# A change to a kernel

A Trainium2 kernel in raw Bass. Each change is traced through the code before it is run; then its result is given, and at the end why.

## The inputs

From the reference program:

~~~python
kernel_name = 'mk_gnn_ffn_d2_gnn_r8_9b8248'
~~~

The reference program's inputs, by name, type and shape:

~~~text
x: float32 [6250, 256]
src: int32 [100000]
dst: int32 [100000]
edge_attr_128: float32 [100000, 128]
L0_gnn_W: float32 [256, 8, 32]
L0_gnn_att_src: float32 [8, 32]
L0_gnn_att_dst: float32 [8, 32]
L0_gnn_bias: float32 [256]
L0_ffn_gamma: float32 [256]
L0_ffn_beta: float32 [256]
L0_ffn_Wr: float32 [256, 8]
L0_ffn_br: float32 [8]
L0_ffn_W1: float32 [8, 256, 512]
L0_ffn_b1: float32 [8, 512]
L0_ffn_W2: float32 [8, 512, 256]
L0_ffn_b2: float32 [8, 256]
L1_gnn_W_edge: float32 [128, 256]
L1_gnn_b_edge: float32 [256]
L1_gnn_W1: float32 [256, 256]
L1_gnn_b1: float32 [256]
L1_gnn_W2: float32 [256, 256]
L1_gnn_b2: float32 [256]
L1_gnn_eps: float32 []
L1_gnn_gamma: float32 [256]
L1_gnn_beta: float32 [256]
L1_ffn_router_w1: float32 [256, 128]
L1_ffn_router_b1: float32 [128]
L1_ffn_router_w2: float32 [128, 6]
L1_ffn_router_b2: float32 [6]
L1_ffn_expert_w1: float32 [6, 256, 256]
L1_ffn_expert_b1: float32 [6, 256]
L1_ffn_expert_w2: float32 [6, 256, 256]
L1_ffn_expert_b2: float32 [6, 256]
L1_ffn_expert_w3: float32 [6, 256, 256]
L1_ffn_expert_b3: float32 [6, 256]
~~~

## The kernel

This version passes the check below. Parts that the changes do not touch are left out, as marked.

~~~python
import concourse.bass as bass
from concourse import mybir
from contextlib import ExitStack
fp32 = mybir.dt.float32
bf16 = mybir.dt.bfloat16
i32 = mybir.dt.int32
u32 = mybir.dt.uint32
ALU = mybir.AluOpType
ACT = mybir.ActivationFunctionType
AX = mybir.AxisListType
P = 128
N = 6250
D = 256
KD = D // P
E = 100000
HEADS = 8
HD = D // HEADS
# ... lines 18 to 24 left out
CB = 8
# ... lines 26 to 34 left out
HC = CB // 2
# ... lines 36 to 38 left out
GN = GT * P
PARTS = 3
GN_BITS = GN.bit_length() - 1
RT = 7
# ... lines 43 to 45 left out
HW = HD + 1
MSG = HEADS * HW
SC = 2 * CB
# ... lines 49 to 59 left out
def gather_semaphore(nc, mem, name):
    return mem.top.enter_context(nc.semaphore(name))
# ... lines 62 to 67 left out
    mem.used = []
# ... lines 69 to 74 left out
    before = eng.snap(further + body)
# ... lines 76 to 78 left out
def phase_load(nc, mem, a):
    with ExitStack() as ctx:
        sem = lambda n: new_semaphore(nc, mem, ctx, n)
        zeroed, made, loaded = sem("ld_zeroed"), sem("ld_made"), sem("ld_loaded")
# ... lines 83 to 121 left out
def phase_edges(nc, mem, a):
    with ExitStack() as ctx:
        sb = lambda n, s, d=fp32: ctx.enter_context(nc.sbuf_tensor(n, s, d))
        sem = lambda n: new_semaphore(nc, mem, ctx, n)
# ... lines 126 to 162 left out
        def _(sp):
# ... lines 164 to 175 left out
            sp.dma_start(raw_next[0:rows, CQ - 1, :],
                         a["dst"][whole + 1:whole + 1 + rows * P].rearrange("(p e) -> p e", e=P)).then_inc(loaded, 16)
            sp.dma_start(raw_next[rows:rows + 1, CQ - 1, 0:E % P - 1],
                         a["dst"][whole + 1 + rows * P:E].unsqueeze(0)).then_inc(loaded, 16)
            sp.wait_ge(step, 6)
            sp.dma_start(mem.reset_flat[0:1].unsqueeze(0), first_reset[:, :]).then_inc(stored, 16)
# ... lines 182 to 190 left out
            sp.dma_start(flat[:, :, :], mem.range_flat[:, :].unsqueeze(0)).then_inc(back, 16)
# ... lines 192 to 198 left out
            sp.dma_start(mem.flags[:, :, :].rearrange("o k w -> o (k w)"),
                         mem.flags_flat[:, :].rearrange("k w -> (k w)").unsqueeze(0)).then_inc(flags_in, 16)
        @block.vector
        def _(dve):
# ... lines 203 to 212 left out
            nc.vector.tensor_scalar(real_min[:, :, :], dstf[:, :, :], 0.0, float(NT * P), ALU.is_lt, ALU.mult).then_inc(step, 1)
# ... lines 214 to 223 left out
            nc.vector.tensor_tensor(falls[:, :, :], falls[:, :, :], real_next[:, :, :], ALU.mult).then_inc(next_step, 1)
            nc.vector.tensor_scalar(reset[:, :, :], reset[:, :, :], -BIG, None, ALU.mult).then_inc(step, 1)
# ... lines 226 to 230 left out
            nc.vector.tensor_scalar(mem.general_steps[:, :], unsorted[:, :], float(NB), None, ALU.mult).then_inc(next_step, 1)
# ... lines 232 to 240 left out
            for src, dst in ((srcf, mem.src_idx), (dstf, mem.dst_e)):
                for q in range(CQ):
# ... lines 243 to 245 left out
                    nc.vector.tensor_copy(dst[:, q * P:q * P + w], ps[:, n_tr % 2, 0:w]).then_inc(ev, 1)
# ... lines 247 to 264 left out
            nc.vector.tensor_scalar(in_order[:, :], unsorted[:, :], -1.0, 1.0, ALU.mult, ALU.add).then_inc(ends_step, 1)
# ... lines 266 to 270 left out
            for h in range(2):
                at = slice(h * HEADS // 2, (h + 1) * HEADS // 2)
                nc.vector.tensor_copy(chain[:, 0, at, 1:SC], any_end[:, 0, 0:SC - 1].unsqueeze(1)
                                      .to_broadcast([NS, HEADS // 2, SC - 1])).then_inc(ends_step, 1)
                nc.vector.tensor_copy(chain[:, 1, at, 1:SC], any_end[:, 1, SC - 1:0:-1].unsqueeze(1)
                                      .to_broadcast([NS, HEADS // 2, SC - 1])).then_inc(ends_step, 1)
# ... lines 277 to 279 left out
            nc.vector.tensor_scalar(mem.flags[:, :, 2], mem.flags[:, :, 2], in_order[:, 0:1], None, ALU.mult).then_inc(ends_step, 1)
# ... lines 281 to 297 left out
def layernorm_stats(nc, mem, name, src, first=None):
    with ExitStack() as ctx:
        sb = lambda n, s: ctx.enter_context(nc.sbuf_tensor(f"{name}_{n}", s, fp32))
        sem = lambda n: new_semaphore(nc, mem, ctx, f"{name}_{n}")
# ... lines 302 to 309 left out
        def _(dve):
# ... lines 311 to 319 left out
            nc.vector.tensor_scalar(mem.mean[:, :], total[:, :], 0.5, None, ALU.mult).then_inc(step, 1)
            nc.vector.scalar_tensor_tensor(diff[:, :], diff[:, :], 0.25, diff[:, :],
                                           op0=ALU.mult, op1=ALU.mult).then_inc(step, 1)
            dve.wait_ge(step, NT + 5)
            nc.vector.scalar_tensor_tensor(var[:, :], m2[:, :], 1.0 / D, diff[:, :],
                                           op0=ALU.mult, op1=ALU.add).then_inc(step, 1)
# ... lines 326 to 334 left out
def phase_project(nc, mem, a):
    WN = MSG + HEADS
    with ExitStack() as ctx:
        sb = lambda n, s: ctx.enter_context(nc.sbuf_tensor(f"pj_{n}", s, fp32))
        sem = lambda n: new_semaphore(nc, mem, ctx, f"pj_{n}")
# ... lines 340 to 346 left out
        ps_t = ctx.enter_context(nc.psum_tensor("pj_pst", [P, KD, GN], fp32))
# ... lines 348 to 350 left out
        h_done, h_taken, a_taken, cleared = sem("h_done"), sem("h_taken"), sem("a_taken"), sem("cleared")
# ... lines 352 to 355 left out
        def _(pool):
            pool.memset(mem.acc[:, :, :], 0.0).then_inc(cleared, 1)
            pool.wait_ge(cleared, 1)
# ... lines 359 to 364 left out
        def _(sp):
            for k in range(KD):
                sp.dma_start(Wh(k)[:, :, 0:HD], a["L0_gnn_W"][k * P:(k + 1) * P, :, :]).then_inc(w_in, 16)
# ... lines 368 to 380 left out
        def _(dve):
            dve.wait_ge(w_in, 64)
            for k in range(KD):
                for w in range(2):
                    nc.vector.tensor_tensor(prod[:, k, w, :].rearrange("p (h d) -> p h d", d=HD), Wh(k)[:, :, 0:HD],
                                            att[:, w, :].rearrange("p (h d) -> p h d", d=HD), ALU.mult).then_inc(prods, 1)
# ... lines 387 to 391 left out
            def apply(g, s, i, nt):
                dve.wait_ge(tr_done, g + 1)
                for j in range(nt):
                    t = g * GT + j
                    nc.vector.tensor_scalar(xs[:, s, j, :], tile_at(mem.X, t), col(mem.mean, t), col(mem.rstd, t),
                                            ALU.subtract, ALU.mult).then_inc(xs_ready, 1)
# ... lines 398 to 426 left out
        def _(act):
            act.sem_inc(h_taken, 2)
            act.sem_inc(hs_free, 2)
            def group(g, s, i, nt):
# ... lines 431 to 434 left out
                for j in range(nt):
                    t = g * GT + j
                    act.wait_ge(h_done, t + 1)
                    nc.scalar.activation(hs[:, s, j, :], ps_h[:, j % 2, 0:WN], ACT.Copy).then_inc(h_taken, 1)
# ... lines 439 to 460 left out
def phase_node_scores(nc, mem):
    with ExitStack() as ctx:
        sb = lambda n, s, d=fp32: ctx.enter_context(nc.sbuf_tensor(f"ns_{n}", s, d))
        sem = lambda n: new_semaphore(nc, mem, ctx, f"ns_{n}")
        both = sb("both", [P, NT, 2 * HEADS])
# ... lines 466 to 491 left out
        def _(dve):
            nc.vector.memset(best_src[:, :, :], -BIG).then_inc(start, 1)
            dve.wait_ge(start, 1)
            def body(b):
                first, count, before = pairs_loop(dve, mem, b)
                for j in range(CB):
                    c = b * CB + j
                    nc.vector.tensor_copy(ends[:, 0, :], cols(mem.src_idx, c, 1).to_broadcast([P, P])).then_inc(ends_ready, 1)
                    nc.vector.tensor_copy(ends[:, 1, :], cols(mem.dst_e, c, 1).to_broadcast([P, P])).then_inc(ends_ready, 1)
# ... lines 501 to 515 left out
                    with dve.Fori(0, count) as r:
                        q, t = before * CB + count * j + r, tile_of(first, r)
# ... lines 518 to 521 left out
                        nc.vector.tensor_scalar(outside[:, :], inside[:, :], BIG, -BIG, ALU.mult, ALU.add).then_inc(step, 1)
                        dve.wait_ge(step, q * STEPS + 2)
                        nc.vector.tensor_tensor(cand[:, :, :], rows[:, :, :],
                                                outside[:, :].unsqueeze(1).to_broadcast([P, HEADS, P]), ALU.add).then_inc(step, 1)
# ... lines 526 to 535 left out
            nc.vector.scalar_tensor_tensor(limit, limit, NEG_SLOPE, limit, op0=ALU.mult, op1=ALU.max).then_inc(split, 1)
            dve.wait_ge(split, 3)
            left = both[:, :, :]
            for k in range(PARTS):
                part = mem.parts[:, :, k * 2 * HEADS:(k + 1) * 2 * HEADS]
                nc.vector.tensor_copy(part, left).then_inc(split, 1)
                dve.wait_ge(split, 2 * k + 4)
                if k < PARTS - 1:
                    nc.vector.tensor_tensor(rest[:, k, :, :], left, part, ALU.subtract).then_inc(split, 1)
# ... lines 545 to 547 left out
        def _(pe):
            def body(b):
                for j in range(CB):
                    c = b * CB + j
# ... lines 552 to 564 left out
def phase_attention(nc, mem, acc):
    LEAD = 3
    with ExitStack() as ctx:
        sb = lambda n, s, d=fp32: ctx.enter_context(nc.sbuf_tensor(f"at_{n}", s, d))
        sem = lambda n: new_semaphore(nc, mem, ctx, f"at_{n}")
        msg = mem.room[:, :].rearrange("p (s c f) -> p s c f", s=SLOTS, c=SC)
        member = [sb(f"member{k}", [P, CB, P]) for k in range(3)]
        member_t = sb("member_t", [P, RING_T * EB], bf16)
        dst_row = sb("dst_row", [P, 2, EB])
        zeros = sb("zeros", [P, CB * PT], bf16)
# ... lines 575 to 577 left out
        score, shift, above = sb("score", [P, HEADS, SC]), sb("shift", [P, HEADS, SC]), sb("above", [P, HEADS, SC])
        run_f, run_b, run_to, run_max = (sb(n, [P, P]) for n in ("run_f", "run_b", "run_to", "run_max"))
        carry_row, carry_col = sb("carry_row", [1, 2, HEADS, SC]), sb("carry_col", [P, 2])
        bound = sb("bound", [1, 2, HEADS])
        early, fall, scale, scale_1 = (sb(n, [1, HEADS]) for n in ("early", "fall", "scale", "scale_1"))
        ps_a = ctx.enter_context(nc.psum_tensor("at_ps", [P, 3, 512], fp32))
# ... lines 584 to 590 stand in the diff
        shifted, weighted, msg_done = sem("shifted"), sem("weighted"), sem("msg_done")
        scale_in, scale_ready, scale_spread, rescaled = sem("scale_in"), sem("scale_ready"), sem("scale_spread"), sem("rescaled")
        first_ready, first_read, first_summed, first_out = \
            sem("first_ready"), sem("first_read"), sem("first_summed"), sem("first_out")
        more_ready, more_read, more_summed, more_out = sem("more_ready"), sem("more_read"), sem("more_summed"), sem("more_out")
        slot_read = sem("slot_read")
        landed = [gather_semaphore(nc, mem, "at_landed" + str(s)) for s in range(SLOTS)]
        reset_in = [sem(f"reset_in{s}") for s in range(2)]
        chain_in = [sem(f"chain_in{s}") for s in range(2)]
        dst_in = [sem(f"dst_in{s}") for s in range(2)]
# ... lines 601 to 606 stand in the diff
        def heads_first(tile, h0):
            return tile[:, :, h0:h0 + HEADS].rearrange("p c h -> p h c")
        def weight_col(s):
            return msg[:, s, :, :].rearrange("p c (h w) -> p h c w", w=HW)[:, :, :, HD]
# ... lines 611 to 619 left out
        def has(n, k):
            return not isinstance(k, int) or k + n < NS
# ... lines 622 to 626 left out
        def _(sp):
            for k in range(NS):
# ... lines 629 to 641 left out
                sp.dma_start(chain_reset[:, k % 2, :], mem.chain_flat[k, :].unsqueeze(0)).then_inc(chain_in[k % 2], 16)
# ... lines 643 to 653 left out
        @block.vector
        def _(dve):
            dve.sem_inc(spread, RING_T)
            dve.sem_inc(first_read, 2)
            dve.sem_inc(more_read, 1)
# ... lines 659 to 666 stand in the diff
            def mark_t(k, s, i):
                for p in range(2):
                    b = 2 * k + p
                    first, count, before = pairs_loop(dve, mem, b)
# ... lines 671 to 676 left out
            def take_spread(k, s):
                for p in range(2):
                    ins = nc.vector.tensor_reduce(of_dst[:, s % 2, p * CB:(p + 1) * CB, :],
                                                  ps_s[:, p, 0:CB * PT].rearrange("p (c k h) -> p c h k", c=CB, k=PARTS),
                                                  AX.X, ALU.add)
                ins.then_inc(taken, 1)
            def scores(k, s, i):
                dve.wait_ge(landed[s], 16 * SC * (i + 1))
                dve.wait_ge(taken, k + 1)
                if not isinstance(k, int) or k > 0:
# ... lines 687 to 690 left out
                nc.vector.scalar_tensor_tensor(score[:, :, :], score[:, :, :], NEG_SLOPE, score[:, :, :],
                                               op0=ALU.mult, op1=ALU.max).then_inc(scored, 1)
# ... lines 693 to 705 left out
            def flag(k, w):
                return mem.flags[0:1, k, w:w + 1] if isinstance(k, int) else \
                    mem.flags[0:1, bass.ds(k, 1), w:w + 1].rearrange("o k w -> o (k w)")
            def carry_over(k, s, i):
# ... lines 710 to 715 left out
                nc.vector.tensor_scalar(fall[:, :], fall[:, :], 0.0, flag(k, 2), ALU.min, ALU.mult).then_inc(chained, 1)
                nc.vector.scalar_tensor_tensor(bound[:, 0, :], carry_row[:, 0, :, SC - 1], flag(k, 0), edge_of[0],
                                               op0=ALU.add, op1=ALU.max).then_inc(chained, 1)
            def scan_edges(k, s, i):
                dve.wait_ge(carry_in, k + 1)
                nc.vector.tensor_tensor_scan(run_to[:, :], resets[:, s % 2, 0, :], turn, carry_col[:, 0:1],
                                             ALU.add, ALU.max).then_inc(scanned, 1)
                dve.wait_ge(scanned, 4 * k + 3)
                nc.vector.tensor_tensor_scan(run_max[:, ::-1], resets[:, s % 2, 1, ::-1], run_to[:, ::-1], carry_col[:, 1:2],
# ... lines 725 to 730 stand in the diff
                nc.vector.tensor_tensor(shift[:, :, :], score[:, :, :], above[:, :, :], ALU.subtract).then_inc(shifted, 1)
            def scale_less_one(k):
                dve.wait_ge(scale_in, k + 1)
                nc.vector.tensor_scalar(scale_1[:, :], scale[:, :], 1.0, None, ALU.subtract).then_inc(scale_ready, 1)
# ... lines 735 to 755 stand in the diff
                with dve.If(count > 1):
                    with dve.Fori(1, count) as r:
                        dve.wait_ge(more_read, further + r)
                        mark(member[2], 2 * k + p, tile_of(first, r)).then_inc(more_ready, 1)
# ... lines 760 to 772 left out
            def body(k, s, i):
# ... lines 774 to 776 left out
                pairs0 = mark_first(k, 0)
# ... lines 778 to 782 left out
                pairs1 = mark_first(k, 1)
                weigh(k, s, 1)
                if has(1, k):
                    scan_step(*nxt)
                    carry_over(*nxt)
                rescale(k, pairs0)
                weigh(k, s, 2)
# ... lines 790 to 800 stand in the diff
        @block.tensor
        def _(pe):
            pe.wait_ge(made, 2)
            def spread_scores(k, s, i, free=None):
                for p in range(2):
                    b = 2 * k + p
                    if p == 0:
                        pe.wait_ge(taken, k)
                    ins = nc.tensor.matmul(ps_s[:, p, 0:CB * PT], zeros[:, 0:P], zeros[:, :],
                                           start=True, stop=False, skip_group_check=True)
# ... lines 811 to 813 left out
                    with pe.Fori(0, count) as r:
                        q, t = before + r, tile_of(first, r)
                        pe.wait_ge(marked, q + 1)
                        for j in range(CB):
# ... lines 818 to 823 left out
            def cross_chunks(k):
                pe.wait_ge(scanned, 4 * k + 2)
                nc.tensor.matmul(ps_c[0:1, 0:VW], run_f[:, P - 1:P], mem.perm[:, 0, :], start=True, stop=False, skip_group_check=True)
                nc.tensor.matmul(ps_c[0:1, VW:2 * VW], run_b[:, 0:1], mem.perm[:, 1, :], start=True, stop=False, skip_group_check=True)
                heads = ps_c[0:1, 0:2 * VW].rearrange("p (w v) -> p w v", v=VW)[:, :, 0:P]\
# ... lines 829 to 831 left out
            def carry_columns(k):
                pe.wait_ge(chained, CHAINED * k + 2)
                for w in range(2):
                    ins = nc.tensor.matmul(ps_t[:, 2 * P + w:2 * P + w + 1], carry_row[:, w, :, :].rearrange("p h c -> p (h c)"),
                                           mem.ones[0:1, 0:1], start=True, stop=True)
                ins.then_inc(carried, 1)
            def turn_max(k):
                pe.wait_ge(scanned, 4 * k + 4)
                nc.tensor.transpose(turn_back, run_max[:, :], mem.ident[:, :]).then_inc(turned_back, 1)
# ... lines 841 to 847 stand in the diff
                    ins = nc.tensor.matmul(ps_a[:, which, 0:MSG], member[which][:, j, :], msg[:, s, c, :], start=(j == 0), stop=False)
                return ins
            def first_half(k, s, p, half):
# ... lines 851 to 856 stand in the diff
                    ins.then_inc(first_read, 1)
            def add_so_far(which, t):
                return nc.tensor.matmul(ps_a[:, which, 0:MSG], mem.ident[:, :], tile_at(acc, t), start=False, stop=True)
            def further_tiles(k, s, p, pairs):
# ... lines 861 to 876 left out
            def body(k, s, i):
                if has(1, k):
                    turn_scores(k + 1)
                pairs0 = body_pairs(pe, mem, 2 * k)
                pairs1 = body_pairs(pe, mem, 2 * k + 1)
# ... lines 882 to 889 left out
                add_so_far(0, pairs0[0]).then_inc(first_summed, 1)
# ... lines 891 to 895 left out
                add_so_far(1, pairs1[0]).then_inc(first_summed, 1)
                further_tiles(k, s, 0, pairs0)
                further_tiles(k, s, 1, pairs1)
                if has(LEAD, k):
                    spread_scores(*later(LEAD, k, s, i), slot_read)
# ... lines 901 to 906 stand in the diff
                act.wait_ge(carried, k + 1)
                nc.scalar.activation(carry_col[:, :], ps_t[:, 2 * P:2 * P + 2], ACT.Copy).then_inc(carry_in, 1)
            def scale_of(k):
                act.wait_ge(chained, CHAINED * k + 5)
# ... lines 911 to 916 stand in the diff
                nc.scalar.activation(tile_at(acc, t), ps_a[:, p, 0:MSG], ACT.Copy).then_inc(first_out, 1)
            def copy_further(k, pairs):
                first, count, _, further = pairs
                with act.If(count > 1):
                    with act.Fori(1, count) as r:
                        act.wait_ge(more_summed, further + r)
                        nc.scalar.activation(tile_at(acc, tile_of(first, r)), ps_a[:, 2, 0:MSG], ACT.Copy).then_inc(more_out, 1)
# ... lines 924 to 926 left out
            def body(k, s, i):
                pairs0 = body_pairs(act, mem, 2 * k)
                pairs1 = body_pairs(act, mem, 2 * k + 1)
# ... lines 930 to 932 left out
                copy_first(k, 0, pairs0[0])
                if has(1, k):
                    weights(k + 1, (s + 1) % SLOTS)
                copy_first(k, 1, pairs1[0])
                copy_further(k, pairs0)
                copy_further(k, pairs1)
            steps(act, body)
def phase_attention_out(nc, mem, a, acc):
    TC = 7
    with ExitStack() as ctx:
        sb = lambda n, s: ctx.enter_context(nc.sbuf_tensor(f"ao_{n}", s, fp32))
        sem = lambda n: new_semaphore(nc, mem, ctx, f"ao_{n}")
# ... lines 945 to 950 left out
        heads = acc[:, :, :].rearrange("p t (h w) -> p t h w", w=HW)
# ... lines 952 to 963 left out
        def _(dve):
            nc.vector.memset(mem.X[:, FULL_T, :], 0.0).then_inc(tail_zero, 1)
            nc.vector.tensor_scalar(den[:, :, :], heads[:, :, :, HD], 1e-16, None, ALU.add).then_inc(step, 1)
# ... lines 967 to 970 left out
            def scale(n):
                t = n * TC
                nc.vector.tensor_tensor(msg[:, n % 2, :, :].rearrange("p t (h d) -> p t h d", d=HD),
                                        heads[:, t:t + TC, :, 0:HD],
                                        den[:, t:t + TC, :].unsqueeze(3).to_broadcast([P, TC, HEADS, HD]),
                                        ALU.mult).then_inc(scaled, 1)
            scale(0)
            for n in range(NT // TC):
                t = n * TC
                part = msg[:, n % 2, :, :]
                dve.wait_ge(scaled, n + 1)
                nc.vector.tensor_tensor(part, part, bias[:, :].unsqueeze(1).to_broadcast([P, TC, D]), ALU.add).then_inc(biased, 1)
# ... lines 983 to 993 left out
def phase_normalize(nc, mem, name, src, dst, bias_ap=None, table=None):
    UN = 7
    with ExitStack() as ctx:
        sb = lambda n, s: ctx.enter_context(nc.sbuf_tensor(f"{name}_{n}", s, fp32))
        sem = lambda n: new_semaphore(nc, mem, ctx, f"{name}_{n}")
# ... lines 999 to 1003 left out
        if table is not None:
            @block.sync
            def _(sp):
                sp.dma_start(bias[:, :], bias_ap.partition_broadcast(P)).then_inc(bias_in, 16)
                for t in range(0, NT, UN):
                    sp.wait_ge(done, NT + t + UN)
                    sp.dma_start(table[t * P:(t + UN) * P, :].rearrange("(t p) f -> p t f", p=P),
                                 dst[:, t:t + UN, 0:D]).then_inc(stored, 16)
                sp.wait_ge(stored, 16 * (NT // UN))
        @block.vector
        def _(dve):
            with dve.Fori(0, NT // UN) as i:
                for j in range(UN):
                    t = i * UN + j
                    nc.vector.tensor_scalar(tile_at(dst, t, D), tile_at(src, t), col(mem.mean, t), col(mem.rstd, t),
                                            ALU.subtract, ALU.mult).then_inc(done, 1)
            dve.wait_ge(done, NT)
            if table is not None:
                dve.wait_ge(bias_in, 16)
                with dve.Fori(0, NT // UN) as i:
                    for j in range(UN):
                        t = i * UN + j
                        nc.vector.tensor_tensor(tile_at(dst, t, D), tile_at(dst, t, D), bias[:, :], ALU.add).then_inc(done, 1)
# ... lines 1027 to 1029 left out
def phase_route(nc, mem, a, m, src):
    NE, BUFS = m.experts, 3
    with ExitStack() as ctx:
        sb = lambda n, s, d=fp32: ctx.enter_context(nc.sbuf_tensor(f"{m.name}r_{n}", s, d))
        pb = lambda n, s: ctx.enter_context(nc.psum_tensor(f"{m.name}r_{n}", s, fp32))
        sem = lambda n: new_semaphore(nc, mem, ctx, f"{m.name}r_{n}")
# ... lines 1036 to 1041 left out
        part = lambda n: sb(n, [P, RT, NE])
# ... lines 1043 to 1048 left out
        before = sb("before", [P, P])
# ... lines 1050 to 1054 left out
        ps_t = pb("pst", [P, 2, KD, GN])
        ps_rh = pb("psrh", [P, GN])
        ps_l = pb("psl", [P, 2, 512])
        ps_c = pb("psc", [P, 512])
        w_in, made, xs_ready, tr_done, xt_ready = sem("w_in"), sem("made"), sem("xs_ready"), sem("tr_done"), sem("xt_ready")
# ... lines 1060 to 1068 left out
        def _(sp):
            sp.dma_start(br[:, :], a[m.router_bias].unsqueeze(0)).then_inc(w_in, 16)
            if m.router_hidden:
                sp.dma_start(wr1[:, :, :], a["L1_ffn_router_w1"].rearrange("(k p) h -> p k h", p=P)).then_inc(w_in, 16)
                sp.dma_start(br1[:, :], a["L1_ffn_router_b1"].unsqueeze(1), allow_slow_non_contiguous=True).then_inc(w_in, 16)
# ... lines 1074 to 1087 left out
        def _(pool):
            pool.iota(number[:, :, :], pattern=[[0, RT], [1, NE]], base=-NE, channel_multiplier=0,
                      allow_small_or_imprecise_dtypes=True).then_inc(made, 1)
            pool.iota(region[:, :, :], pattern=[[0, RT], [REGION, NE]], base=0, channel_multiplier=0,
                      allow_small_or_imprecise_dtypes=True).then_inc(made, 1)
            pool.memset(before[:, :], 1.0).then_inc(made, 1)
            pool.memset(keep[:, :, :], 1.0).then_inc(made, 1)
            pool.wait_ge(made, 4)
            pool.affine_select(out=before[:, :], in_=before[:, :], compare_op=ALU.is_ge, fill=0.0,
                               base=-1, pattern=[[1, P]], channel_multiplier=-1).then_inc(made, 1)
            pool.memset(keep[:, :, 0], 0.0).then_inc(made, 1)
            pool.memset(chosen[:, :, :], 0.0).then_inc(made, 1)
            pool.memset(pad[:, :, :], 0.0).then_inc(made, 1)
            pool.iota(pad_id[:, :], pattern=[[2, GT]], base=2 * NT * P, channel_multiplier=2 * GT,
                      allow_small_or_imprecise_dtypes=True).then_inc(made, 1)
            pool.wait_ge(made, 9)
            pool.tensor_copy(pad[:, :, D], pad_id[:, :]).then_inc(made, 1)
# ... lines 1105 to 1115 left out
        def _(dve):
# ... lines 1117 to 1123 left out
            def apply(n):
# ... lines 1125 to 1127 left out
                for j in range(RT):
                    t = n * RT + j
                    v.tensor_scalar(xs[:, s, j, 0:D], tile_at(src, t, D), col(mem.mean, t), col(mem.rstd, t),
                                    ALU.subtract, ALU.mult).then_inc(xs_ready, 1)
            def choose(n):
# ... lines 1133 to 1155 left out
                v.tensor_tensor_scan(so_far[:, :, :].rearrange("p e t -> p (e t)"), keep[:, :, :].rearrange("p e t -> p (e t)"),
                                     chosen[:, :, :].rearrange("p e t -> p (e t)"), 0.0, ALU.mult, ALU.add).then_inc(sel_ready, 1)
# ... lines 1158 to 1168 left out
            dve.wait_ge(made, 10)
# ... lines 1170 to 1192 left out
        def _(pe):
# ... lines 1194 to 1228 left out
            for n, h, u, t0, nt in halves:
# ... lines 1230 to 1232 left out
                if h == 0 and n >= 1:
                    if n == 1:
                        pe.wait_ge(made, 10)
# ... lines 1236 to 1238 left out
        def _(act):
            act.wait_ge(w_in, 16 * m.router_loads)
            for n, h, u, t0, nt in halves:
                act.wait_ge(tr_done, u + 1)
                feature_major(nc, m, xT[:, u % 2, :, :], ps_t[:, u % 2, :, :], nt * P).then_inc(xt_ready, 1)
                if m.router_hidden:
                    act.wait_ge(rh_done, u + 1)
                    nc.scalar.activation(rh[:, u % 2, 0:nt * P], ps_rh[:, 0:nt * P], ACT.Relu, bias=br1[:, 0:1]).then_inc(rh_ready, 1)
                    if h == 0 and n >= 1:
                        act.wait_ge(raised, n)
                        nc.scalar.activation(L[:, :, :], L[:, :, :], ACT.Exp).then_inc(softened, 1)
            if m.router_hidden:
                act.wait_ge(raised, NR)
                nc.scalar.activation(L[:, :, :], L[:, :, :], ACT.Exp).then_inc(softened, 1)
            act.wait_ge(exp_in, 1)
            nc.scalar.activation(ex[:, :], diff[:, :], ACT.Exp).then_inc(exp_done, 1)
# ... lines 1255 to 1261 left out
def phase_experts(nc, mem, a, m):
    NE, LAYERS = m.experts, len(m.weights)
# ... lines 1264 to 1266 left out
    with ExitStack() as ctx:
        sb = lambda n, s, d=fp32: ctx.enter_context(nc.sbuf_tensor(f"{m.name}e_{n}", s, d))
        pb = lambda n, s: ctx.enter_context(nc.psum_tensor(f"{m.name}e_{n}", s, fp32))
        sem = lambda n: new_semaphore(nc, mem, ctx, f"{m.name}e_{n}")
# ... lines 1271 to 1280 left out
        ps_t = pb("pst", [P, KD, GN])
# ... lines 1282 to 1378 left out
        def _(act):
# ... lines 1380 to 1387 left out
            for l in range(hiddens):
                nc.scalar.activation(B[l][:, :, :].rearrange("p e b -> p (e b)"), ps_t[:, 0, l * NE * HB:(l + 1) * NE * HB],
                                     ACT.Copy).then_inc(b_ready, 1)
            act.wait_ge(b_ready, hiddens)
            def turned(g):
                act.wait_ge(tr_done, g + 1)
                feature_major(nc, m, xT, ps_t, GN).then_inc(xt_ready, 1)
                act.wait_ge(dest_ready, g if isinstance(g, int) and g > 0 else (g if not isinstance(g, int) else 1))
# ... lines 1396 to 1408 left out
def phase_combine(nc, mem, m, out=None):
    TC = 7
    STEPS = NT // TC
    with ExitStack() as ctx:
        sb = lambda n, s, d=fp32: ctx.enter_context(nc.sbuf_tensor(f"{m.name}c_{n}", s, d))
        sem = lambda n: new_semaphore(nc, mem, ctx, f"{m.name}c_{n}")
# ... lines 1415 to 1419 left out
        def _(dve):
            for n in range(STEPS):
                s = n % 2
                dve.wait_ge(rows_in[s], 16 * (n // 2 + 1))
                for w in range(2):
                    for j in range(TC):
                        t = n * TC + j
                        ins = nc.vector.scalar_tensor_tensor(tile_at(mem.X, t), rows[:, s, j, w, :], m.w12[:, t, w:w + 1],
                                                             tile_at(mem.X, t), op0=ALU.mult, op1=ALU.add)
# ... lines 1429 to 1453 left out
def sparse_moe(nc, mem, a, m, src, out=None):
# ... lines 1455 to 1464 left out
def phase_edge_messages(nc, mem, a, acc):
    RING = 4
    with ExitStack() as ctx:
        sb = lambda n, s, d=fp32: ctx.enter_context(nc.sbuf_tensor(f"em_{n}", s, d))
        pb = lambda n, s: ctx.enter_context(nc.psum_tensor(f"em_{n}", s, fp32))
        sem = lambda n: new_semaphore(nc, mem, ctx, f"em_{n}")
        We = sb("We", [P, D])
        msg = sb("msg", [P, RING, CB, D])
        attr = sb("attr", [P, 2, CB, ED])
        attr_t = sb("attr_t", [P, 2, EB])
        member = [sb(f"member{k}", [P, CB, P]) for k in range(3)]
        ps_t = pb("pst", [P, 2, HC * P])
        ps_e = [pb(f"pse{s}", [P, HC, D]) for s in range(2)]
        ps_a = pb("psa", [P, 2, 512])
        cleared, w_in, part_in = sem("cleared"), sem("w_in"), sem("part_in")
        tr_done, at_ready, e_done = sem("tr_done"), sem("at_ready"), sem("e_done")
        add_done, relu_done = sem("add_done"), sem("relu_done")
        first_ready, more_ready = sem("first_ready"), sem("more_ready")
        summed, acc_done, slot_read = sem("summed"), sem("acc_done"), sem("slot_read")
        landed = [gather_semaphore(nc, mem, "em_landed" + str(s)) for s in range(RING)]
        attr_in = [sem(f"attr_in{s}") for s in range(2)]
# ... lines 1486 to 1496 left out
        def _(sp):
            sp.dma_start(We[:, :], a["L1_gnn_W_edge"]).then_inc(w_in, 16)
            def load(b, s, i):
                sp.wait_ge(tr_done, 2 * b + 2)
                if isinstance(b, int) and b == NB - 1:
# ... lines 1502 to 1507 left out
                else:
                    rows = a["edge_attr_128"][b * EB:(b + 1) * EB, :] if isinstance(b, int) else \
# ... lines 1510 to 1513 left out
        def _(pool):
            for b in range(NB):
# ... lines 1516 to 1518 left out
                for j in range(CB):
                    c = b * CB + j
                    pool.indirect_dma_start(msg[:, s, j, :], None, mem.xn_table[:, :],
                                            bass.IndirectOffsetOnAxis(ap=mem.src_idx[:, c:c + 1].bitcast(u32), axis=0))\
                        .then_inc(landed[s], 16)
        @block.vector
        def _(dve):
            dve.sem_inc(acc_done, 1)
            nc.vector.memset(acc[:, :, 0:D], 0.0).then_inc(cleared, 1)
            dve.wait_ge(cleared, 1)
            def mark(dst, b, t):
                return nc.vector.scalar_tensor_tensor(dst[:, :, :], mem.iota_row[:, :].unsqueeze(1).to_broadcast([P, CB, P]),
                                                      col(mem.neg_base, t),
                                                      cols(mem.dst_e, b * CB, CB).unsqueeze(2).to_broadcast([P, CB, P]),
                                                      op0=ALU.subtract, op1=ALU.is_equal)
            def mark_first(b, s):
                first, _, _ = pairs_loop(dve, mem, b)
                mark(member[s % 2], b, first).then_inc(first_ready, 1)
            def add(b, s, i):
                dve.wait_ge(landed[s], 16 * CB * (i + 1))
                for h in range(2):
                    half = slice(h * HC, (h + 1) * HC)
                    dve.wait_ge(e_done, 2 * b + (h + 5))
                    nc.vector.tensor_tensor(msg[:, s, half, :], ps_e[h][:, :, :], msg[:, s, half, :], ALU.add)\
                        .then_inc(add_done, 1)
            def accumulate(q, t, bank):
                dve.wait_ge(acc_done, q + 1)
                dve.wait_ge(summed, q + 2)
                nc.vector.tensor_tensor(tile_at(acc, t, D), ps_a[:, bass.ds(bank, 1), 0:D].rearrange("p a f -> p (a f)"),
                                        tile_at(acc, t, D), ALU.add).then_inc(acc_done, 1)
            first, _, _ = pairs_loop(dve, mem, 0)
            mark(member[0], 0, first).then_inc(first_ready, 1)
            add(0, 0, 0)
            def body(b, s, i):
                first, count, before, further = body_pairs(dve, mem, b)
                with dve.If(count > 1):
                    with dve.Fori(1, count) as r:
                        dve.wait_ge(summed, before + r + is_further(r))
                        mark(member[2], b, tile_of(first, r)).then_inc(more_ready, 1)
# ... lines 1558 to 1564 left out
        def _(pe):
# ... lines 1566 to 1569 left out
            def turn(b, s, i, free=None):
                pe.wait_ge(attr_in[s % 2], 16 * (i + 1))
                for h in range(2):
                    pe.wait_ge(at_ready, 2 * b + (h + 1))
                    for j in range(HC):
                        ins = nc.tensor.transpose(ps_t[:, h, j * P:(j + 1) * P], attr[:, s % 2, h * HC + j, :], mem.ident[:, :])
# ... lines 1576 to 1578 left out
            def edge_linear(b, s):
                for h in range(2):
                    pe.wait_ge(at_ready, 2 * b + (h + 3))
                    pe.wait_ge(add_done, 2 * b + (h - 1))
                    for j in range(HC):
                        c = h * HC + j
                        ins = nc.tensor.matmul(ps_e[h][:, j, :], attr_t[:, s % 2, c * P:(c + 1) * P], We[:, :], start=True, stop=True)
                    ins.then_inc(e_done, 1)
            def products(bank, marks, s, b):
                for j in range(CB):
                    if bank == 0 and j % HC == 0:
                        pe.wait_ge(relu_done, 2 * b + (j // HC + 1))
                    ins = nc.tensor.matmul(ps_a[:, bank, 0:D], marks[:, j, :], msg[:, s, j, :], start=(j == 0), stop=(j == CB - 1))
# ... lines 1592 to 1594 left out
            for h in range(2):
                pe.wait_ge(at_ready, h + 3)
                for j in range(HC):
                    c = h * HC + j
                    ins = nc.tensor.matmul(ps_e[h][:, j, :], attr_t[:, 0, c * P:(c + 1) * P], We[:, :], start=True, stop=True)
                ins.then_inc(e_done, 1)
            def body(b, s, i):
# ... lines 1602 to 1608 left out
                products(0, member[s % 2], s, b).then_inc(summed, 1)
                with pe.If(count > 1):
                    with pe.Fori(1, count) as r:
                        pe.wait_ge(more_ready, further + r)
                        pe.wait_ge(acc_done, before + r + is_further(r))
                        products(1, member[2], s, b).then_inc(summed, 1)
            batches(pe, body)
        @block.scalar
        def _(act):
            act.sem_inc(at_ready, 2)
            def take_attr(b, s):
                for h in range(2):
                    act.wait_ge(tr_done, 2 * b + (h + 5))
                    act.wait_ge(e_done, 2 * b + (h + 1))
                    nc.scalar.activation(attr_t[:, s % 2, h * HC * P:(h + 1) * HC * P], ps_t[:, h, :], ACT.Copy)\
                        .then_inc(at_ready, 1)
            take_attr(0, 0)
            take_attr(1, 1)
            def body(b, s, i):
                for h in range(2):
                    half = slice(h * HC, (h + 1) * HC)
                    act.wait_ge(add_done, 2 * b + (h + 1))
                    nc.scalar.activation(msg[:, s, half, :], msg[:, s, half, :], ACT.Relu).then_inc(relu_done, 1)
# ... lines 1632 to 1634 left out
def phase_node_mlp(nc, mem, a, acc):
    LN_ = (N - NG * GN)
    with ExitStack() as ctx:
        sb = lambda n, s, d=fp32: ctx.enter_context(nc.sbuf_tensor(f"ml_{n}", s, d))
        pb = lambda n, s: ctx.enter_context(nc.psum_tensor(f"ml_{n}", s, fp32))
        sem = lambda n: new_semaphore(nc, mem, ctx, f"ml_{n}")
# ... lines 1641 to 1650 left out
        scale, shift, std = sb("scale", [P, KD]), sb("shift", [P, KD]), sb("std", [P, KD])
        yT = sb("yT", [P, 2, KD, GN])
        ps_t = pb("pst", [P, KD, GN])
# ... lines 1654 to 1669 left out
        def _(dve):
# ... lines 1671 to 1674 left out
            def group(g, nt):
                dve.wait_ge(tr_done, g + 1)
                for j in range(nt):
                    t = g * GT + j
                    s = j % 2
                    nc.vector.tensor_scalar(xn[:, s, :], tile_at(mem.X, t), col(mem.mean, t), col(mem.rstd, t),
                                            ALU.subtract, ALU.mult).then_inc(xn_done, 1)
                    dve.wait_ge(xn_done, t + 1)
                    nc.vector.scalar_tensor_tensor(hs[:, j, :], xn[:, s, :], eps1[:, 0:1], tile_at(acc, t, D),
                                                   op0=ALU.mult, op1=ALU.add).then_inc(hs_ready, 1)
# ... lines 1685 to 1698 left out
            nc.vector.tensor_scalar(shift[:, :], mv[:, :, 1], EPS, None, ALU.add).then_inc(step, 1)
# ... lines 1700 to 1702 left out
            nc.vector.tensor_tensor(scale[:, :], scale[:, :], vecs[:, 2, :], ALU.mult).then_inc(step, 1)
            dve.wait_ge(step, 6)
            nc.vector.tensor_tensor(shift[:, :], mv[:, :, 0], scale[:, :], ALU.mult).then_inc(step, 1)
            dve.wait_ge(step, 7)
            nc.vector.tensor_tensor(shift[:, :], vecs[:, 3, :], shift[:, :], ALU.subtract).then_inc(scaled, 1)
# ... lines 1708 to 1746 left out
        def _(act):
            act.wait_ge(w_in, 16 * 7)
            def group(g, nt):
                w = nt * P
                act.wait_ge(tr_done, g + 2)
                nc.scalar.activation(hT[:, :, 0:w], ps_t[:, :, 0:w], ACT.Copy).then_inc(ht_ready, 1)
# ... lines 1753 to 1765 left out
            nc.scalar.activation(std[:, :], shift[:, :], ACT.Sqrt).then_inc(rooted, 1)
# ... lines 1767 to 1775 left out
def build(nc, a, out):
    mem = Mem()
    mem.NBP = CQ * BQ
    top = ExitStack()
    with top:
        sb = lambda n, s, d=fp32: top.enter_context(nc.sbuf_tensor(n, s, d))
        mem.x_sorted = nc.dram_tensor("x_sorted", [8 * REGION, XW], fp32, kind="Internal").ap()
        mem.y_table = nc.dram_tensor("y_table", [2 * NT * P + 2 * GN, D], fp32, kind="Internal").ap()
        mem.tick = top.enter_context(nc.semaphore("tick"))
        mem.rooted = top.enter_context(nc.semaphore("rooted"))
        mem.roots = 0
        mem.used, mem.top = [], top
        dr = lambda n, s, d=fp32: nc.dram_tensor(n, s, d, kind="Internal").ap()
        mem.dst_flat, mem.reset_flat = dr("dst_flat", [NCH * P]), dr("reset_flat", [NCH * P + 1])
        mem.chain_flat, mem.flags_flat = dr("chain_flat", [NS, 2 * P]), dr("flags_flat", [NS, 3])
        mem.range_flat = dr("range_flat", [2, mem.NBP], i32)
        mem.h_table, mem.xn_table = dr("h_table", [NT * P, MSG]), dr("xn_table", [NT * P, D])
        mem.ident = sb("ident", [P, P])
        mem.perm = sb("perm", [P, 2, VW])
        mem.flags = sb("flags", [1, NS, 3])
        mem.iota_row = sb("iota_row", [P, P])
        mem.node_id = sb("node_id", [P, NT])
        mem.neg_base = sb("neg_base", [P, NT])
        mem.ones = sb("ones", [P, P])
        mem.zeros = sb("zeros", [P, P])
        mem.src_idx = sb("src_idx", [P, NCH], i32)
        mem.dst_e = sb("dst_e", [P, NCH])
        mem.general_steps = sb("general_steps", [1, 1], i32)
        mem.ranges = sb("ranges", [1, mem.NBP], i32)
        mem.mean, mem.rstd = sb("mean", [P, NT]), sb("rstd", [P, NT])
        mem.room = sb("room", [P, SLOTS * SC * MSG])
        mem.X = mem.room[:, 0:NT * D].rearrange("p (t f) -> p t f", f=D)
        mem.spare = mem.room[:, NT * D:]
        acc = mem.acc = sb("acc", [P, NT, MSG])
        with ExitStack() as inner:
            mem.parts = inner.enter_context(nc.sbuf_tensor("parts", [P, NT, PT], bf16))
# ... lines 1812 to 1866 left out
~~~

## The check

Each version is built for the chip and then run in the instruction-level simulator with its race detector on. The run must end, and the outputs must be finite and agree with the reference within bounds. A version can fail by a data race, a semaphore race, a deadlock, NaN or inf, wrong values, a read of memory that it has not written, or a refusal by the build. The simulator fills memory that was never written with NaN and refuses most reads of bytes that still belong to an earlier tile.

## Change 1, to the kernel above

~~~diff
--- before.py
+++ after.py
@@ -584,7 +584,8 @@
         ps_s = ctx.enter_context(nc.psum_tensor("at_pss", [P, 2, 512], fp32))
         ps_t = ctx.enter_context(nc.psum_tensor("at_pst", [P, 512], fp32))
         ps_c = ctx.enter_context(nc.psum_tensor("at_psc", [P, 512], fp32))
-        ps_r = ctx.enter_context(nc.psum_tensor("at_psr", [P, 512], fp32))
+        ps_w = ctx.enter_context(nc.psum_tensor("at_psw", [P, 512], fp32))
+        iota_in = sem("iota_in")
         made, marked, spread, taken = sem("made"), sem("marked"), sem("spread"), sem("taken")
         scored, turned, scanned, crossed = sem("scored"), sem("turned"), sem("scanned"), sem("crossed")
         chained, carried, carry_in, turned_back = sem("chained"), sem("carried"), sem("carry_in"), sem("turned_back")
@@ -601,6 +602,9 @@
         CHAINED = 6
         turn = ps_t[:, 0:P]
         turn_back = ps_t[:, P:2 * P]
+        scale_of_tile = ps_c[:, 3 * P:3 * P + HEADS]
+        weight = ps_w[:, 0:P].rearrange("p (c h) -> p c h", h=HEADS)
+        iota_row = ps_w[:, P:2 * P]
         cross = [ps_c[0:1, w * VW:w * VW + P] for w in range(2)]
         edge_of = [ps_c[0:1, w * VW + P:(w + 1) * VW] for w in range(2)]
         block = ctx.enter_context(nc.Block())
@@ -659,8 +663,9 @@
             nc.vector.memset(zeros[:, :], 0.0).then_inc(made, 1)
             nc.vector.memset(bound[:, :, :], -BIG).then_inc(made, 1)
             dve.wait_ge(made, 2)
+            dve.wait_ge(iota_in, 1)
             def mark(dst, b, t):
-                return nc.vector.scalar_tensor_tensor(dst[:, :, :], mem.iota_row[:, :].unsqueeze(1).to_broadcast([P, CB, P]),
+                return nc.vector.scalar_tensor_tensor(dst[:, :, :], iota_row.unsqueeze(1).to_broadcast([P, CB, P]),
                                                       col(mem.neg_base, t),
                                                       cols(mem.dst_e, b * CB, CB).unsqueeze(2).to_broadcast([P, CB, P]),
                                                       op0=ALU.subtract, op1=ALU.is_equal)
@@ -725,6 +730,8 @@
                                              ALU.add, ALU.max).then_inc(scanned, 1)
             def shift_scores(k, s, i):
                 dve.wait_ge(turned_back, k + 1)
+                if not isinstance(k, int) or k > 0:
+                    dve.wait_ge(weighted, 2 * k)
                 nc.vector.tensor_tensor(above[:, :, :], turn_back.rearrange("p (h c) -> p h c", c=SC),
                                         heads_first(of_dst[:, s % 2, :, :], HEADS), ALU.max).then_inc(shifted, 1)
                 dve.wait_ge(shifted, 2 * k + 1)
@@ -735,21 +742,22 @@
             def mark_first(k, p):
                 b = 2 * k + p
                 pairs = body_pairs(dve, mem, b)
+                dve.wait_ge(weighted, 2 * k + 1)
                 dve.wait_ge(first_read, b + 1)
                 mark(member[p], b, pairs[0]).then_inc(first_ready, 1)
                 return pairs
             def weigh(k, s, quarter):
-                dve.wait_ge(weighted, k + 1)
                 part = msg[:, s, quarter * HC:(quarter + 1) * HC, :].rearrange("p c (h w) -> p (c h) w", w=HW)
+                by = weight[:, quarter * HC:(quarter + 1) * HC, :].rearrange("p c h -> p (c h)")
                 nc.vector.tensor_tensor(part[:, :, 0:HD], part[:, :, 0:HD],
-                                        part[:, :, HD:HW].to_broadcast([P, HC * HEADS, HD]), ALU.mult).then_inc(msg_done, 1)
+                                        by.unsqueeze(2).to_broadcast([P, HC * HEADS, HD]), ALU.mult).then_inc(msg_done, 1)
             def rescale(k, pairs):
                 first, _, _, further = pairs
                 dve.wait_ge(scale_spread, k + 1)
                 dve.wait_ge(first_out, 2 * k + 2)
                 dve.wait_ge(more_out, further + 1)
                 of_tile = tile_at(acc, first).rearrange("p (h w) -> p h w", w=HW)
-                nc.vector.scalar_tensor_tensor(of_tile, ps_r[:, 0:HEADS].unsqueeze(2).to_broadcast([P, HEADS, HW]), 1.0, of_tile,
+                nc.vector.scalar_tensor_tensor(of_tile, scale_of_tile.unsqueeze(2).to_broadcast([P, HEADS, HW]), 1.0, of_tile,
                                                op0=ALU.add, op1=ALU.mult).then_inc(rescaled, 1)
             def mark_further(k, p, pairs):
                 first, count, _, further = pairs
@@ -790,11 +798,11 @@
                 if has(1, k):
                     scan_edges(*nxt)
                 weigh(k, s, 3)
+                mark_further(k, 0, pairs0)
+                mark_further(k, 1, pairs1)
                 if has(1, k):
                     shift_scores(*nxt)
                     scale_less_one(k + 1)
-                mark_further(k, 0, pairs0)
-                mark_further(k, 1, pairs1)
                 if has(LEAD, k):
                     mark_t(*later(LEAD, k, s, i))
             steps(dve, body)
@@ -841,7 +849,7 @@
             def spread_scale(k):
                 pe.wait_ge(scale_ready, k + 1)
                 pe.wait_ge(first_ready, 2 * k + 1)
-                nc.tensor.matmul(ps_r[:, 0:HEADS], member[0][0:1, 0, :], scale_1[:, :], start=True, stop=True).then_inc(scale_spread, 1)
+                nc.tensor.matmul(scale_of_tile, member[0][0:1, 0, :], scale_1[:, :], start=True, stop=True).then_inc(scale_spread, 1)
             def products(which, k, s, p, half):
                 for j in range(half * HC, (half + 1) * HC):
                     c = p * CB + j
@@ -851,6 +859,8 @@
                 if half == 0:
                     pe.wait_ge(first_ready, 2 * k + p + 1)
                     pe.wait_ge(first_out, 2 * k + p + 1)
+                if p == 0 and half == 0:
+                    pe.wait_ge(weighted, 2 * k + 2)
                 pe.wait_ge(msg_done, 4 * k + 2 * p + half + 1)
                 ins = products(p, k, s, p, half)
                 if half == 1:
@@ -901,6 +911,7 @@
             steps(pe, body)
         @block.scalar
         def _(act):
+            nc.scalar.activation(iota_row, mem.iota_row[:, :], ACT.Copy).then_inc(iota_in, 1)
             act.sem_inc(first_out, 2)
             act.sem_inc(more_out, 1)
             def take_carry(k):
@@ -911,6 +922,7 @@
                 nc.scalar.activation(scale[:, :], fall[:, :], ACT.Exp).then_inc(scale_in, 1)
             def weights(k, s):
                 act.wait_ge(shifted, 2 * k + 2)
+                nc.scalar.activation(weight.rearrange("p c h -> p h c"), shift[:, :, :], ACT.Exp).then_inc(weighted, 1)
                 nc.scalar.activation(weight_col(s), shift[:, :, :], ACT.Exp).then_inc(weighted, 1)
             def copy_first(k, p, t):
                 act.wait_ge(first_summed, 2 * k + p + 1)
~~~

### Trace

1. Hunks, all in `phase_attention`.
- H1: `ps_r` is replaced by `ps_w` [P, 512] fp32; new semaphore `iota_in`.
- H2: new views `scale_of_tile` (`ps_c` columns 384..391), `weight` (`ps_w` 0..127), `iota_row` (`ps_w` 128..255).
- H3: DVE waits `iota_in` ≥ 1; `mark` reads the PSUM `iota_row`.
- H4: `shift_scores` waits `weighted` ≥ 2k for k > 0.
- H5: `mark_first` waits `weighted` ≥ 2k+1; `weigh` loses its wait and reads `weight`; `rescale` reads `scale_of_tile`.
- H6: both `mark_further` calls move ahead of `shift_scores(*nxt)` and `scale_less_one`.
- H7: `spread_scale` writes `scale_of_tile`.
- H8: `first_half` waits `weighted` ≥ 2k+2 at p = 0, half = 0.
- H9: ACT copies `mem.iota_row` to `iota_row` first.
- H10: `weights` issues two Exps, each incrementing `weighted`.

2. Space and shapes. Banks: `ps_a` 3, `ps_s` 2, `ps_t`, `ps_c`, `ps_w` 1 each, 8 as before. SC = 16, SC × HEADS = 128, so `weight` is [P, 16, 8]; as "p h c" it matches `shift` [P, 8, 16]. `by` is HC × HEADS = 32 contiguous columns in the (c h) order of `part`. All PSUM writes are fp32. `mark`, `weigh` and `rescale` each have one PSUM tensor input, the limit the Trainium skill, PSUM — Partial Sum Buffer, gives for VectorE; `col(mem.neg_base, t)` is a pointer scalar. Operands are legal.

3. First writes. `iota_row`: H9 writes it, and `dve.wait_ge(iota_in, 1)` precedes every `mark`. `weight`: first Exp of `weights(k)`, `weighted` = 2k+1. The remaining `weighted` waits printed are 2k, 2k+1 and 2k+2. k = 0: `mark_first` needs 1, PE needs 2. k = 5: 11 and 12, `shift_scores(5)` needs 10. All fit two increments per step from one engine. The wait removed from `weigh` is replaced by the one in `mark_first(k, 0)`, which stands ahead of the printed `weigh` calls; `weigh(k, s, 0)` is in lines 774 to 782, left out.

4. Can ACT write the `ps_w` bank while DVE reads it? ACT's write in `weights(k+1)` waits `shifted` ≥ 2k+4, the last instruction of `shift_scores(k+1)`. DVE reads of step k (`mark_first`, four `weigh`, and after H6 both `mark_further`) are issued ahead of it. The next read, `mark_first(k+1, 0)`, waits `weighted` ≥ 2k+3. Between them stands `mark_t(*later(LEAD, ...))`, with no printed wait on `weighted`. Its loop is lines 671 to 676, left out. The printed `mark` writes `dst[:, :, :]` of [P, CB, P], while `member_t` is 2-D bf16 and `dst_row` exists for a transposed mark, so nothing printed shows `mark_t` reading `iota_row`. No collision is shown; the place stays open.

5. Are DVE's reads of `weight` covered by an increment before ACT overwrites it? `weigh(k, s, 3)` increments `msg_done`; ACT waits on `shifted`, incremented by a later DVE instruction on completion. The same PSUM page gives the VectorE queue as strict FIFO. The subtract that gives `shifted` = 2k+4 is held by `dve.wait_ge(shifted, 2 * k + 1)` of step k+1 until the `above` instruction, issued after `weigh(k, s, 3)`, has completed. ACT's `act.wait_ge(shifted, 2 * k + 2)` on that subtract's increment carries the order.

6. `shift`: both Exps of `weights(k)` read it, and `shift_scores(k+1)` rewrites it after `weighted` ≥ 2(k+1) = 2k+2, the second Exp. For k+1 = 1 the wait is 2, which `weights(0)` reaches. H4 closes it.

7. `weight_col(s)`: written by the second Exp (2k+2), read by PE in `products`. H8 waits 2k+2 in `first_half(k, s, 0, 0)`; later halves and `further_tiles` follow on the PE sequencer. `weigh` touches columns 0:HD only, disjoint from column HD.

8. Does H6 create a cycle? New DVE order in body k: `mark_further(k, 0)`, `mark_further(k, 1)`, then `shift_scores(k+1)`. ACT order, unchanged: `copy_first(k, 0)`, `weights(k+1)`, `copy_first(k, 1)`, `copy_further(k, pairs0)`, `copy_further(k, pairs1)`. So every `copy_further` of step k sits behind `shifted` ≥ 2k+4, and that now sits behind all further marks of step k.
Let F be `further` for batch 2k; `more_read` and `more_out` both start at 1. With F = 0:
- First further tile: DVE `more_read` ≥ 1 passes, `member[2]` is marked, PE accumulates into `ps_a[:, 2]`.
- Second further tile in the step: DVE needs `more_read` ≥ 2, which PE gives after reading mark 1. PE's products for tile 2 must hold until ACT has copied `ps_a[:, 2]` of tile 1, since it is one bank.
- Third further tile: DVE needs `more_read` ≥ 3, which needs PE's products for tile 2, which need `more_out` from `copy_further`, which is behind `weights(k+1)`, which needs `shift_scores(k+1)`, which is behind this mark.
The PE side is lines 861 to 876, left out, but the single bank `ps_a[:, 2, 0:MSG]` that ACT copies forces the dependency. Three further tiles in one step close a cycle. With two, DVE gets past both marks provided PE raises `more_read` for tile 1 without ACT's step-k copies; `add_so_far(1, ...)` precedes `further_tiles` and needs `first_out` ≥ 2k+2 at most in printed lines, which `copy_first(k-1, 1)` gives.

9. How many further tiles does a step hold? A step covers SC × P = 2048 edges. E / N = 16 edges per node, so a 128-node tile has about 2048 edges and a batch of 1024 covers half a tile when `dst` is in order. A step then crosses about one tile boundary, at times two: `count` is 1 or 2 per batch, further tiles 0 to 2. For unsorted `dst`, a batch would span nearly all 49 tiles and the cycle of step 8 would be certain on step 0. The input generator is not printed. The kernel's scan and chain code is built for ordered `dst`, with `unsorted` as a separate flag. For ordered input no third tile arises except with very sparse tiles.

10. `scale_of_tile` now shares the `ps_c` bank with `cross` and `edge_of`. `edge_of[0]` is `P:VW` and feeds `bound[:, 0, :]` of HEADS columns, so VW = 136 and the region is 0..271, partition 0; 384..391 is disjoint in bytes. Bank order on DVE in body k: `scan_step(k+1)`, `carry_over(k+1)`, `rescale(k)`. `rescale` waits `scale_spread` ≥ k+1. PE's `cross_chunks(k+2)` waits `scanned` ≥ 4k+10, given in body k+1, after `rescale(k)`. `spread_scale(k)` needs only `scale_ready` ≥ k+1 and `first_ready` ≥ 2k+1 in its own lines. DVE reads `edge_of` in `carry_over(k+1)`, after `cross_chunks(k+1)`. If PE issues `spread_scale(k)` before `cross_chunks(k+1)`, DVE's wait on `crossed` orders it; if after, it can overlap those reads in quadrant 0. The PE order is lines 882 to 895, left out. Written-bits: a `start=True` of `spread_scale` inside the open `cross_chunks` group would clear them, but that group is issued within one function call. `start=True` in `cross_chunks` clears bits only, so `scale_of_tile` data survives until `rescale`.

11. Weighing. No printed line gives a fault certain on every schedule. Possible ones, in order: a bank conflict on `ps_c` (step 10, hidden PE order), a conflict of `mark_t` with ACT's `weight` write (step 4, hidden loop), a deadlock at three further tiles (steps 8 and 9, input dependent). The riskiest new access is ACT's write of `weight` into the bank DVE reads; `act.wait_ge(shifted, 2 * k + 2)` closes it on one side and `dve.wait_ge(weighted, 2 * k + 1)` on the other. The forecast is a pass, with moderate confidence.

Verdict before the run: it passes the check (chance of passing: 60 in 100).

### Result

The version passed the check. It also gave the right result on a Trainium2 chip.

## Why change 1 passed

A near version failed with a data race:

~~~text
PsumBankConflict: PSUM bank conflict (core 0): PE WRITE(at_pst) and the earlier Activation WRITE(at_pst) both use PSUM bank 5, partitions 0-31, and nothing orders them: the earlier instruction is Activation instruction #67 and engine PE is only synchronized with Activation instructions through #66.
Prior Instruction I-11090 : ACT Activation wait:S[at_shifted]>=2 out=[dt.float32@at_pst_set+384:[[512, 128], [1, 8], [8, 16]]] in=[dt.float32@at_shift_set:[[128, 128], [1, 128]], 0, 1, 0] func=ActivationFunctionType.Exp  update:S[at_weighted]++1
[cut]
~~~

From that version to this one (the hunks that bear on the fault; 7 others are left out):

~~~diff
--- before.py
+++ after.py
@@ -585,5 +585,6 @@
         ps_t = ctx.enter_context(nc.psum_tensor("at_pst", [P, 512], fp32))
         ps_c = ctx.enter_context(nc.psum_tensor("at_psc", [P, 512], fp32))
-        ps_r = ctx.enter_context(nc.psum_tensor("at_psr", [P, 512], fp32))
+        ps_w = ctx.enter_context(nc.psum_tensor("at_psw", [P, 512], fp32))
+        iota_in = sem("iota_in")
         made, marked, spread, taken = sem("made"), sem("marked"), sem("spread"), sem("taken")
         scored, turned, scanned, crossed = sem("scored"), sem("turned"), sem("scanned"), sem("crossed")
@@ -602,6 +603,7 @@
         turn = ps_t[:, 0:P]
         turn_back = ps_t[:, P:2 * P]
-        weight = ps_t[:, 3 * P:4 * P].rearrange("p (c h) -> p c h", h=HEADS)
-        iota_row = ps_r[:, P:2 * P]
+        scale_of_tile = ps_c[:, 3 * P:3 * P + HEADS]
+        weight = ps_w[:, 0:P].rearrange("p (c h) -> p c h", h=HEADS)
+        iota_row = ps_w[:, P:2 * P]
         cross = [ps_c[0:1, w * VW:w * VW + P] for w in range(2)]
         edge_of = [ps_c[0:1, w * VW + P:(w + 1) * VW] for w in range(2)]
@@ -738,9 +743,9 @@
                 b = 2 * k + p
                 pairs = body_pairs(dve, mem, b)
+                dve.wait_ge(weighted, 2 * k + 1)
                 dve.wait_ge(first_read, b + 1)
                 mark(member[p], b, pairs[0]).then_inc(first_ready, 1)
                 return pairs
             def weigh(k, s, quarter):
-                dve.wait_ge(weighted, 2 * k + 1)
                 part = msg[:, s, quarter * HC:(quarter + 1) * HC, :].rearrange("p c (h w) -> p (c h) w", w=HW)
                 by = weight[:, quarter * HC:(quarter + 1) * HC, :].rearrange("p c h -> p (c h)")
@@ -753,5 +758,5 @@
                 dve.wait_ge(more_out, further + 1)
                 of_tile = tile_at(acc, first).rearrange("p (h w) -> p h w", w=HW)
-                nc.vector.scalar_tensor_tensor(of_tile, ps_r[:, 0:HEADS].unsqueeze(2).to_broadcast([P, HEADS, HW]), 1.0, of_tile,
+                nc.vector.scalar_tensor_tensor(of_tile, scale_of_tile.unsqueeze(2).to_broadcast([P, HEADS, HW]), 1.0, of_tile,
                                                op0=ALU.add, op1=ALU.mult).then_inc(rescaled, 1)
             def mark_further(k, p, pairs):
@@ -794,9 +799,9 @@
                     scan_edges(*nxt)
                 weigh(k, s, 3)
+                mark_further(k, 0, pairs0)
+                mark_further(k, 1, pairs1)
                 if has(1, k):
                     shift_scores(*nxt)
                     scale_less_one(k + 1)
-                mark_further(k, 0, pairs0)
-                mark_further(k, 1, pairs1)
                 if has(LEAD, k):
                     mark_t(*later(LEAD, k, s, i))
@@ -845,5 +850,5 @@
                 pe.wait_ge(scale_ready, k + 1)
                 pe.wait_ge(first_ready, 2 * k + 1)
-                nc.tensor.matmul(ps_r[:, 0:HEADS], member[0][0:1, 0, :], scale_1[:, :], start=True, stop=True).then_inc(scale_spread, 1)
+                nc.tensor.matmul(scale_of_tile, member[0][0:1, 0, :], scale_1[:, :], start=True, stop=True).then_inc(scale_spread, 1)
             def products(which, k, s, p, half):
                 for j in range(half * HC, (half + 1) * HC):
~~~

The rule comes from the Trainium skill, PSUM — Partial Sum Buffer: two engines on one bank × quadrant at once collide, even on disjoint columns. The message applies the same rule.

The weak place is the new Exp that writes `weight` into PSUM; it stands in both versions. In the near version `weight = ps_t[:, 3 * P:4 * P]`, columns 384..511, which is the `at_pst_set+384` of I-11090. Its wait `at_shifted>=2` makes it `weights(0)`. PE writes that bank through `turn_back` and `carry_columns`. The part of the message shown does not name the PE instruction; it is likely `turn_scores(k + 1)` at the head of PE's body, ahead of the `weighted` wait in `first_half`.

Here `weight = ps_w[:, 0:P]`, and `spread_scale` writes `scale_of_tile` in `ps_c`, so no printed PE instruction writes `ps_w`. That leaves ACT against DVE. `act.wait_ge(shifted, 2 * k + 2)` holds the Exp behind `shift_scores`, which now follows `weigh` and both `mark_further` calls. `dve.wait_ge(weighted, 2 * k + 1)` in `mark_first` holds the next reads behind the Exp.

The cycle at three further tiles in one step is likely present in this version for such input; not run. The chip run gave the right result; its input is not printed.

The trace in hindsight. Steps 4 and 5 decided it, with step 3's `weighted` counts. The trace never stated that no printed PE instruction writes `ps_w`; in the near version PE did write the bank that held `weight`, and its failure turns on that.

Resting on left-out lines or a guess: step 3 (`weigh(k, s, 0)`), step 4 (`mark_t`), step 8 (PE's `further_tiles`), step 9 (ordered `dst`), step 10 (VW = 136, the wait on `crossed`, PE's order).

The pass settles, for this input, the `mark_t` and `ps_c` conflicts and the deadlock: none was reported. It does not settle the step 8 cycle for three further tiles in a step.

To carry over. When an operand moves from SBUF into spare columns of a PSUM tensor, list every engine that touches that bank and find a wait in each direction between the new access and each of them. Disjoint columns in one bank × quadrant give no protection.
